# A change to a kernel

A Trainium2 kernel in raw Bass. Each change is traced through the code before it is run; then its result is given, and at the end why.

## The inputs

The reference program's inputs, by name, type and shape:

~~~text
x: float32 [8, 128, 128]
ctx_1024: float32 [8, 77, 128]
mask_1x1xSxS2_bk1: bool [1, 1, 128, 77]
L0_attn_ln_gamma: float32 [128]
L0_attn_ln_beta: float32 [128]
L0_attn_w_qkv: float32 [128, 384]
L0_attn_b_qkv: float32 [384]
L0_attn_w_out: float32 [128, 128]
L0_attn_b_out: float32 [128]
L0_xattn_Wq: float32 [128, 128]
L0_xattn_Wkv: float32 [128, 256]
L0_xattn_Wp: float32 [128, 128]
L0_xattn_bp: float32 [128]
L0_xattn_ln_g: float32 [8]
L0_xattn_ln_b: float32 [8]
L0_ffn_gate_w: float32 [8, 128]
L0_ffn_down_w: float32 [8, 64, 128]
L0_ffn_down_b: float32 [8, 64]
L0_ffn_up_w: float32 [8, 128, 64]
L0_ffn_up_b: float32 [8, 128]
L1_attn_ln_w: float32 [128]
L1_attn_ln_b: float32 [128]
L1_attn_r_w1: float32 [128, 64]
L1_attn_r_b1: float32 [64]
L1_attn_r_w2: float32 [64, 1]
L1_attn_r_b2: float32 [1]
L1_attn_Wq: float32 [128, 128]
L1_attn_bq: float32 [128]
L1_attn_Wk: float32 [128, 128]
L1_attn_bk: float32 [128]
L1_attn_Wv: float32 [128, 128]
L1_attn_bv: float32 [128]
L1_attn_Wo: float32 [128, 128]
L1_attn_bo: float32 [128]
L1_attn_in_w: float32 [128, 512]
L1_attn_conv_w: float32 [256, 4]
L1_attn_conv_b: float32 [256]
L1_attn_xproj_w: float32 [256, 40]
L1_attn_dt_w: float32 [8, 256]
L1_attn_dt_b: float32 [256]
L1_attn_A_log: float32 [256, 16]
L1_attn_Dp: float32 [256]
L1_attn_out_w: float32 [256, 128]
L1_xattn_W_q: float32 [128, 128]
L1_xattn_W_k: float32 [128, 128]
L1_xattn_W_v: float32 [128, 128]
L1_xattn_W_o: float32 [128, 128]
L1_ffn_gate_w: float32 [128, 8]
L1_ffn_Wg: float32 [8, 128, 256]
L1_ffn_Wu: float32 [8, 128, 256]
L1_ffn_Wd: float32 [8, 256, 128]
~~~

## The kernel

This version passes the check below. Parts that the changes do not touch are left out, as marked.

~~~python
from contextlib import ExitStack
import math
import numpy as np
import concourse.bass as bass
from concourse import mybir
F32 = mybir.dt.float32
BF16 = mybir.dt.bfloat16
U8 = mybir.dt.uint8
ALU = mybir.AluOpType
ACT = mybir.ActivationFunctionType
AX = mybir.AxisListType
B, T, D = 8, 128, 128
H, HD = 16, 8
G = 4
J = H // G
NU = B * G
NC = 77
VW = 32
HB = B // 2
E0, BN = 8, 64
KSEL = T // 4
TS = T - KSEL
DC, DS, DTR = 4, 16, 8
DIN = 2 * D
NH = DIN // 128
# ... lines 26 to 30 left out
class Ring:
    def __init__(self, banks, full, copied, jobs):
        self.banks, self.full, self.copied, self.jobs = banks, full, copied, jobs
        self.index = {name: n for n, name in enumerate(jobs)}
        self.filled = self.emptied = 0
    def fill(self, pe, name):
        n, size = self.filled, len(self.banks)
        assert self.jobs[n] == name, (self.jobs[n], name)
        if n >= size:
            pe.wait_ge(self.copied, n - size + 1)
        self.filled += 1
        return self.banks[n % size]
    def take(self, reader, name):
        n = self.emptied
        assert self.jobs[n] == name, (self.jobs[n], name)
        reader.wait_ge(self.full, n + 1)
        self.emptied += 1
        return self.banks[n % len(self.banks)]
    def wait_copied(self, eng, *names):
        eng.wait_ge(self.copied, max(self.index[n] for n in names) + 1)
    def drain(self, pe):
        if self.filled:
            pe.wait_ge(self.copied, self.filled)
# ... lines 54 to 62 left out
class Attention:
    def __init__(self, sem, name, nk, scale, kM, V, Wo, XB, Xout, masked=False):
        self.nk, self.scale, self.kM, self.V = nk, scale, kM, V
# ... lines 66 to 94 left out
ACT_JOBS = (["ctxT.0", "ctxT.1", "x0T.0", "x0T.1", "q1.0", "k1.0", "q1.1", "k1.1"]
            + ["x1T.0", "down3T", "up3T", "gate3T", "x1T.1", "k2.0", "k2.1", "q2T.0", "q2T.1"]
            + ["x2T.0"] + [f"hid.{t}.{c}" for c in range(2) for t in range(4)]
            + ["xnT.0", "xnT.1", "router.0", "router.1", "srow.0", "srow.1", "W5T", "xprojT", "Wdt.0", "Wdt.1", "k5.0", "k5.1", "v5.0", "v5.1", "xpT.0", "xpT.1"]
            + ["qa", "ka", "permT.0", "permT.1"] + [f"conv.{h}.{c}" for h in range(2) for c in range(2)]
            + [f"delta.{h}.{c}" for h in range(2) for c in range(2)] + [f"z.{h}.{c}" for h in range(2) for c in range(2)]
# ... lines 101 to 107 stand in the diff
        _build(nc, ctx, a, out)
def _build(nc, ctx, a, out):
    def sb(name, shape, dt=F32):
        return ctx.enter_context(nc.sbuf_tensor(name, shape, dt))
    def sem(name):
        return ctx.enter_context(nc.semaphore(name))
    PS = ctx.enter_context(nc.psum_tensor("PS", [128, 8, 512], F32))
    ident = sb("ident", [128, 128])
    identb = sb("identb", [128, 128], BF16)
    before = sb("before", [128, 128])
    after = sb("after", [128, 128])
    colnum = sb("colnum", [128, 128])
# ... lines 120 to 128 stand in the diff
    table_out = sb("table_out", [128, 8])
    gamma1 = sb("gamma1", [128, 1]); beta1 = sb("beta1", [128, 1])
    Wqkv1 = sb("Wqkv1", [128, 3 * D]); bqk1 = sb("bqk1", [128, 2]); bv1 = sb("bv1", [128, D])
    Wo1 = sb("Wo1", [128, D]); bo1 = sb("bo1", [128, D])
    Wq2 = sb("Wq2", [128, D]); Wkv2 = sb("Wkv2", [128, 2 * D]); Wp2 = sb("Wp2", [128, D]); bp2 = sb("bp2", [128, D])
# ... lines 134 to 152 left out
    inw4 = sb("inw4", [128, 2 * DIN]); convw = sb("convw", [128, DIN, DC]); convb = sb("convb", [128, NH])
    convin = sb("convin", [128, DC, DIN])
    xprojT = sb("xprojT", [DTR, NH, 128])
    Wdt = sb("Wdt", [128, NH, DIN])
    xproj = sb("xproj", [128, NH, DTR + 2 * DS]); dtw = sb("dtw", [DTR, DIN]); dtb = sb("dtb", [128, NH])
    Alog = sb("Alog", [128, NH, DS]); Aneg = sb("Aneg", [128, NH, DS]); Dp = sb("Dp", [128, NH])
    outw4 = sb("outw4", [128, NH, D])
    gate6 = sb("gate6", [128, E1])
    X = [sb(f"X{i}", [128, B, D]) for i in range(2)]
    XH = sb("XH", [128, B, D])
    XB = sb("XB", [128, B, D])
    xT = sb("xT", [128, B, T])
    ctxT = sb("ctxT", [128, B, NC])
    qT = sb("qT", [128, B, T])
    big = sb("big", [128, J * B * T + B * H * VW])
    kM1 = big[:, 0:J * B * T].rearrange("p (j b t) -> p j b t", j=J, b=B)
    V1 = big[:, J * B * T:].rearrange("p (b h w) -> p b h w", b=B, h=H)
    kM2 = sb("kM2", [128, J, B, NC]); V2full = sb("V2", [128, B * H * VW]); V2 = V2full[0:NC].rearrange("p (b h w) -> p b h w", b=B, h=H)
    kM5 = sb("kM5", [128, J, B, NC]); V5 = sb("V5", [NC, B, H, VW])
    mb1 = sb("mb1", [128, J]); sc2 = sb("sc2", [128, J]); sh2 = sb("sh2", [128, J]); mb4 = sb("mb4", [128, J])
    qc = sb("qc", [128, B, D]); sq = sb("sq", [128, B, D])
# ... lines 174 to 176 left out
    att = sb("att", [128, 2 * H * T])
    PT = att[:].rearrange("p (i g j t) -> p i g j t", i=2, g=G, j=J)
    mxp = sb("mxp", [128, 3, G, 32]); negsel = sb("negsel", [128, J, T], BF16); selc = sb("selc", [128, J])
# ... lines 180 to 188 left out
    dring = Ring([4, 5, 6, 7], sem("dve_bank_full"), sem("dve_bank_copied"), DVE_JOBS)
# ... lines 190 to 192 left out
    def event(name):
        if name not in ev:
            ev[name] = sem(name)
        return ev[name]
# ... lines 197 to 211 left out
    loads = {
# ... lines 213 to 236 left out
        "bc4": [(posbias[TS:T, :], row(a["L1_attn_bo"], KSEL))],
        "ssm": [(inw4[:], a["L1_attn_in_w"]),
                (convw[:], a["L1_attn_conv_w"].rearrange("(o n) c -> o n c", o=1).to_broadcast([128, DIN, DC])),
                (convb[:], a["L1_attn_conv_b"].rearrange("(h p) -> p h", p=128)),
                (xproj[:], a["L1_attn_xproj_w"].rearrange("(h p) n -> p h n", p=128)),
# ... lines 242 to 255 left out
    W768 = B * TS
    du = untransposed[:].rearrange("p (h n) -> p h n", h=NH)
    xc = V2full[:, 0:NH * W768].rearrange("p (h n) -> p h n", h=NH)
    zs = V2full[:, NH * W768:2 * NH * W768].rearrange("p (h n) -> p h n", h=NH)
    delta = big[:, 0:2 * W768].rearrange("p (h n) -> p h n", h=NH)
    def spare(t):
        return t[:].rearrange("p b d -> p (b d)")[:, 0:W768]
# ... lines 263 to 276 stand in the diff
    sp_relu = big[:, 8 * W768:10 * W768].rearrange("p (h n) -> p h n", h=NH)
    PADT = DC - 1 + T
    xpT = sb("xpT", [128, B, PADT])
    hrT = big[0:D // 2, 2 * B * T:3 * B * T].rearrange("p (b t) -> p b t", b=B)
    Srow = big[:, 0:B * T].rearrange("p (b t) -> p b t", b=B)
    scol = sb("scol", [128, B]); gt = big[:, B * T:2 * B * T].rearrange("p (b t) -> p b t", b=B); eq = V2full[:, 2 * NH * W768:2 * NH * W768 + B * T].rearrange("p (b t) -> p b t", b=B)
    rank = sb("rank", [128, B]); ties = sb("ties", [128, B]); sel = sb("sel", [128, B]); unsel = sb("unsel", [128, B]); cumU = sb("cumU", [128, B])
    pos = sb("pos", [128, B]); posa = sb("posa", [128, B])
    Perm = gt; PermT = eq
    qTa = ctxT[:].rearrange("p b t -> p (b t)")[:, 0:B * KSEL].rearrange("p (b k) -> p b k", b=B); kMa = att[:, 1536:1536 + J * B * KSEL].rearrange("p (j b k) -> p j b k", j=J, b=B); va = R[:, 0:2, :]
    Pa = convw[:].rearrange("p n c -> p (n c)").rearrange("p (n k) -> p n k", k=KSEL)
    PaT = XB[:].rearrange("p b d -> p (b d)").rearrange("p (n k) -> p n k", k=KSEL)
    mxa = sb("mxa", [128, 2 * H]); sma = sb("sma", [128, 2 * H])
# ... lines 290 to 299 stand in the diff
    g8 = sb("g8", [8, 8]); m8 = sb("m8", [8, 1]); c8 = sb("c8", [8, 8]); t64 = sb("t64", [8, 8, 8]); e64 = sb("e64", [8, 8, 8])
    r8 = sb("r8", [8, 8]); cT = sb("cT", [128, 8]); cexp = sb("cexp", [128, 4, B])
    aff = sb("aff", [128, B, E1]); am = sb("am", [128, B])
    hidE = [big[:, i * NI * B * T:(i + 1) * NI * B * T].rearrange("p (i n) -> p i n", i=NI) for i in range(2)]
    Wg6 = V2full[:, 0:E1 * IW].rearrange("p (e n) -> p e n", e=E1)
    Wu6 = V2full[:, E1 * IW:2 * E1 * IW].rearrange("p (e n) -> p e n", e=E1)
    Wd6 = big[:, 2 * NI * B * T:2 * NI * B * T + E1 * NI * D].rearrange("p (e n) -> p e n", e=E1 * NI)
    silu6 = [kM2flat[:, i * 512:(i + 1) * 512] for i in range(4)]
    block = ctx.enter_context(nc.Block())
    @block.sync
    def _(sp):
# ... lines 311 to 316 stand in the diff
        sp.dma_start(Wd6, a["L1_ffn_Wd"].rearrange("e (i p) d -> p (e i) d", p=128)).then_inc(experts_loaded, 16)
        for c in range(2):
            sp.wait_ge(event("out_ready"), c + 1)
            sp.dma_start(out.rearrange("b t d -> t b d")[:, c * HB:(c + 1) * HB, :],
                         X[0][:, c * HB:(c + 1) * HB, :]).then_inc(stored, 16)
        sp.wait_ge(stored, 32)
    @block.gpsimd
    def _(pool):
        P_ = nc.gpsimd
        def step(ins):
            pool.wait_ge(pool_step.sem, pool_step.then(ins))
        def affine(t, op, pattern, multiplier=1):
            return P_.affine_select(out=t, in_=t, compare_op=op, fill=1.0, base=0, pattern=pattern,
                                    channel_multiplier=multiplier)
        P_.memset(ident[:], 0.0)
        P_.memset(neg_half[:], -0.5)
        P_.memset(half_bh[:], -0.5)
        P_.memset(upb3[:], 0.0).then_inc(event("upb_zero"), 1)
        step(P_.memset(eps_col[:], EPS))
        affine(ident[:], ALU.not_equal, [[-1, 128]]).then_inc(const_ready, 1)
        pool.wait_ge(const_ready, 1)
# ... lines 338 to 344 stand in the diff
        affine(identb[:], ALU.not_equal, [[-1, 128]])
        affine(before[:], ALU.is_ge, [[1, 128]], -1)
        affine(after[:], ALU.is_ge, [[-1, 128]])
        affine(earlier[:], ALU.is_ge, [[-1, 8], [1, 8]], 0)
        def value_ones(*values):
            for v in values:
                ins = P_.memset(v[:, :, :, HD:VW], 0.0)
            step(ins)
            for v in values:
                ins = P_.memset(v[:, :, :, HD:HD + 1], 1.0)
            ins.then_inc(event("v_ones"), 1)
        powers = Count(ln_rstd)
        def rstds():
            for c in range(2):
                pool.wait_ge(ln_var, powers.n + 1)
                h = slice(c * HB, (c + 1) * HB)
                powers.then(P_.tensor_tensor(out=rstd[:, h], in0=ve[:, h], in1=neg_half[:], op=ALU.pow))
        def attention_pool(at, later=None):
            for b in range(B):
                pool.wait_ge(at.eps_ready, b + 1)
                P_.tensor_tensor(out=rstd[:, b:b + 1], in0=ve[:, b:b + 1], in1=neg_half[:, 0:1], op=ALU.pow)\
# ... lines 366 to 368 left out
        def wide(bias):
            return bias[:].rearrange("p (o n) -> p o n", o=1).to_broadcast([128, B, D])
        rstds()
        P_.iota(colnum[:], pattern=[[1, 128]], base=0, channel_multiplier=0, allow_small_or_imprecise_dtypes=True)
        P_.iota(slot_base[:], pattern=[[0, 1]], base=TS, channel_multiplier=1, allow_small_or_imprecise_dtypes=True)
        P_.memset(xpT[:, :, 0:DC - 1], 0.0)
# ... lines 375 to 382 stand in the diff
            dring.wait_copied(pool, "kv.3")
            P_.tensor_tensor(out=sq[0:NC], in0=qc[0:NC], in1=qc[0:NC], op=ALU.mult).then_inc(event("k_sq"), 1)
        k_parts = iter(K_PARTS)
        def key_rstds():
# ... lines 387 to 390 left out
            P_.tensor_tensor(out=hr1[0:NC, n], in0=hvar[0:NC, n], in1=half_bh[0:NC, 0:n.stop - n.start], op=ALU.pow)\
                .then_inc(event("k_rstd"), 1)
        def residual1():
            loaded(pool, "x0", "x1", "a1")
            step(P_.tensor_tensor(out=XB[:], in0=X[0][:], in1=X[0][:], op=ALU.add))
            P_.tensor_tensor(out=XB[:], in0=XB[:], in1=wide(bo1), op=ALU.add).then_inc(at1.xb_ready, 1)
        def residual2():
            loaded(pool, "l2")
            P_.tensor_tensor(out=XB[:], in0=X[1][:], in1=wide(bp2), op=ALU.add).then_inc(at2.xb_ready, 1)
# ... lines 400 to 405 left out
        pool.wait_ge(aring.full, aring.index["k2.1"] + 1)
        P_.tensor_tensor(out=sq[:, 0:HB], in0=qc[:, 0:HB], in1=qc[:, 0:HB], op=ALU.mult).then_inc(event("q_sq"), 1)
        pool.wait_ge(at1.x_ready, B)
        residual2()
# ... lines 410 to 418 stand in the diff
            pool.wait_ge(event("ve4_ready"), c + 1)
            P_.tensor_tensor(out=rstd4[:, h], in0=ve4[:, h], in1=neg_half[:], op=ALU.pow).then_inc(event("rstd4_ready"), 1)
        for c in range(2):
            h = slice(c * HB, (c + 1) * HB)
            P_.tensor_tensor(out=rstd[:, h], in0=ve[:, h], in1=neg_half[:], op=ALU.pow).then_inc(event("rstd3_ready"), 1)
        pool.wait_ge(event("equal_scores"), 1)
        P_.tensor_tensor(out=eq, in0=eq, in1=before[:].rearrange("p (o t) -> p o t", o=1).to_broadcast([128, B, T]),
# ... lines 426 to 429 left out
        P_.tensor_tensor(out=qGa, in0=qTa.rearrange("p (o b) k -> p o b k", o=1).to_broadcast([128, G, B, KSEL]),
                         in1=groupmask[:].rearrange("p (g o q) -> p g o q", o=1, q=1).to_broadcast([128, G, B, KSEL]),
                         op=ALU.mult).then_inc(event("qa_copies"), 1)
        aring.wait_copied(pool, "conv.1.1")
        for h in range(NH):
            P_.tensor_scalar(out=xD[:, h * W768:(h + 1) * W768], in0=xc[:, h, :], scalar1=Dp[:, h:h + 1], scalar2=None,
# ... lines 436 to 446 stand in the diff
        rstds()
    @block.scalar
    def _(act):
        A_ = nc.scalar.activation
        def step(ins):
            act.wait_ge(act_step.sem, act_step.then(ins))
        def copy_out(name, dst, view, func=ACT.Identity, **kw):
            A_(dst, view(aring.take(act, name)), func, **kw).then_inc(aring.copied, 1)
        def masked(name, dst, view, scale, shift):
            i = aring.take(act, name)
            for j in range(J):
                ins = A_(dst(j), view(i), ACT.Identity, scale=scale[:, j:j + 1],
                         **({"bias": shift[:, j:j + 1]} if shift is not None else {}))
            ins.then_inc(aring.copied, 1)
# ... lines 461 to 466 left out
        def attention_scalar(at, between):
            nk = at.nk
            for i in range(-2, B + 4):
                if 0 <= i - 1 < B:
# ... lines 471 to 473 left out
                    A_(outT[:], bank4(6), ACT.Copy).then_inc(at.outT_copied, 1)
                if -1 <= i < B + 2:
                    lo, hi = (0 if i + 1 < B else T), (2 * T if i >= 2 else T)
                    act.wait_ge(at.flipped_ready, i + 2)
                    A_(flipped[:, i % 2, lo:hi], PS[:, 7, lo:hi], ACT.Copy).then_inc(at.flipped_copied, 1)
                if 0 <= i < B:
                    if i >= 2:
                        act.wait_ge(at.pv_done, i - 1)
                    for g in range(G):
                        act.wait_ge(at.shifted_ready, G * i + g + 1)
                        A_(PT[0:nk, i % 2, g], bank4(at.bank(("exp", i), g), nk), ACT.Exp, scale=at.scale)\
# ... lines 485 to 488 left out
        def table(func):
            k = next(tables)
            A_(table_out[:, k:k + 1], eps_col[:], func)
# ... lines 492 to 517 left out
        A_(hr0[:], hss[:], ACT.Sqrt, scale=1.0 / HD, bias=eps_col[:]).then_inc(event("q_std"), 1)
# ... lines 519 to 524 left out
        A_(g8[:], g8[:], ACT.Exp).then_inc(event("gate3_exp"), 1)
# ... lines 526 to 535 left out
        copy_out("xprojT", xprojT[:], lambda i: PS[0:DTR, i, 0:NH * 128].rearrange("p (h n) -> p h n", h=NH))
        for h in range(NH):
            copy_out(f"Wdt.{h}", Wdt[:, h, :], lambda i: PS[:, i, 0:DIN])
# ... lines 539 to 543 left out
        for c in range(2):
            copy_out(f"xpT.{c}", xpT[:, c * HB:(c + 1) * HB, DC - 1:], bank4, scale=lnwb4[:, 0:1], bias=lnwb4[:, 1:2])
# ... lines 546 to 551 left out
        W384 = HB * TS
        def conv_silu(h, c):
            copy_out(f"conv.{h}.{c}", xc[:, h, c * W384:(c + 1) * W384], lambda i: PS[:, i, 0:W384], ACT.Silu,
# ... lines 555 to 557 left out
        A_(Pa, Pa, ACT.Exp, scale=1 / math.sqrt(HD)).then_inc(event("pa_exp"), 1)
        loaded(act, "ssm")
        A_(Aneg[:], Alog[:], ACT.Exp).then_inc(event("a_exp"), 1)
# ... lines 561 to 563 left out
        for h in range(NH):
            for c in range(2):
                i = aring.take(act, f"delta.{h}.{c}")
                w = slice(c * W384, (c + 1) * W384)
                A_(sp_abs[:, h, w], PS[:, i, 0:W384], ACT.Abs, bias=dtb[:, h:h + 1])
                A_(sp_relu[:, h, w], PS[:, i, 0:W384], ACT.Relu, bias=dtb[:, h:h + 1]).then_inc(aring.copied, 1)
            act.wait_ge(aring.copied, aring.emptied)
            A_(sp_exp[:, h, :], sp_abs[:, h, :], ACT.Exp, scale=-1.0).then_inc(event("sp_exp"), 1)
        for h in range(NH):
            act.wait_ge(event("sp_exp"), h + 1)
            A_(sp_log[:, h, :], sp_exp[:, h, :], ACT.Ln, bias=1.0).then_inc(event("sp_log"), 1)
        table(ACT.Exp)
        for h in range(NH):
            for c in range(2):
                copy_out(f"z.{h}.{c}", zs[:, h, c * W384:(c + 1) * W384], lambda i: PS[:, i, 0:W384], ACT.Copy)
        def decay(n):
            s, h = n // NH, n % NH
            if n < NH:
                act.wait_ge(event("delta_ready"), n + 1)
            if n >= NDA:
                act.wait_ge(event("h_ready"), n - NDA + 1)
# ... lines 585 to 602 stand in the diff
        for c in range(2):
            copy_out(f"q5.{c}", half(qT, c), bank4)
        attention_scalar(at5, {B: lambda: copy_out("x5T.0", half(xT, 0), bank4)})
        for k in range(E1 * NI * 2):
            if k == NI * 2:
                dring.wait_copied(act, "logits6")
                A_(aff[:], aff[:], ACT.Exp).then_inc(event("aff_exp"), 1)
# ... lines 610 to 612 left out
            A_(silu6[k % 4], PS[:, k % 2, :], ACT.Silu).then_inc(event("silu_ready"), 1)
    @block.vector
    def _(dve):
        V_ = nc.vector
        def step(ins):
            dve.wait_ge(dve_step.sem, dve_step.then(ins))
        def take(name):
            return dring.take(dve, name)
# ... lines 621 to 633 left out
        def norm_apply(src, dst, done, c):
            norm_apply.taken += 1
            dve.wait_ge(ln_rstd, norm_apply.taken)
            for b in range(c * HB, (c + 1) * HB):
                ins = V_.tensor_scalar(dst[:, b, :], src[:, b, :], mv[:, b, 0:1], rstd[:, b:b + 1],
                                       ALU.subtract, ALU.mult)
            ins.then_inc(event(done), 1)
        norm_apply.taken = 0
        def centre(W, k):
            w = W.rearrange("p (h d) -> p h d", h=H)
            step(V_.tensor_reduce(wmean[:, k, :], w, axis=AX.X, op=ALU.add))
            step(V_.tensor_scalar(wmean[:, k, :], wmean[:, k, :], 1.0 / HD, None, ALU.mult))
            return V_.tensor_tensor(w, w, wmean[:, k, :].rearrange("p (h o) -> p h o", o=1).to_broadcast([128, H, HD]),
                                    ALU.subtract)
        def head_sums(rows, squares, sums):
            dve.wait_ge(event(squares), 1)
            V_.tensor_reduce(hss[0:rows], sq[0:rows].rearrange("p b (h d) -> p (b h) d", d=HD), axis=AX.X,
# ... lines 651 to 659 left out
        def attention_vector(at, between):
            nk = at.nk
            def maximum(b, g):
# ... lines 663 to 665 left out
                V_.tensor_reduce(mxp[:, b % 3, g, 0:J],
                                 PS[:, at.bank(("max", b), g), 0:J * nk].rearrange("p (j k) -> p j k", j=J),
                                 axis=AX.X, op=ALU.max).then_inc(at.max_ready, 1)
            def remainder(b, k):
# ... lines 670 to 674 left out
                V_.tensor_tensor(mxp[:, b % 3, :, J * (k + 1):J * (k + 2)], whole, upper(mxp)[:, b % 3, :, J * k:J * (k + 1)],
                                 ALU.subtract).then_inc(at.part_ready, 1)
            o = PS[:, 6, :].rearrange("p (h w) -> p h w", h=H)
            for i in range(-2, B + 4):
# ... lines 679 to 719 left out
                if left:
                    dve.wait_ge(at.rstd_ready, b + 1)
                    V_.tensor_scalar(at.Xout[:, b, :], R[:, b, :], mv[:, b, 0:1], rstd[:, b:b + 1],
                                     ALU.subtract, ALU.mult).then_inc(at.x_ready, 1)
# ... lines 724 to 752 left out
        for p in range(4):
            kv = PS[0:NC, take(f"kv.{p}"), :].rearrange("p (b n) -> p b n", b=2)
            V_.tensor_copy(qc[0:NC, 2 * p:2 * p + 2, :], kv[:, :, 0:D])
            V_.tensor_copy(V2[:, 2 * p:2 * p + 2, :, 0:HD], kv[:, :, D:2 * D].rearrange("p b (h d) -> p b h d", h=H))\
                .then_inc(dring.copied, 1)
        for c in range(2):
            i = take(f"v1.{c}")
            V_.tensor_tensor(V1[:, c * HB:(c + 1) * HB, :, 0:HD],
                             bank4(i).rearrange("p b (h d) -> p b h d", h=H),
                             bv1[:].rearrange("p (o h d) -> p o h d", o=1, h=H).to_broadcast([128, HB, H, HD]),
                             ALU.add).then_inc(dring.copied, 1)
# ... lines 764 to 783 left out
        for c in range(2):
            V_.tensor_copy(half(qc, c), bank4(take(f"q2.{c}"))).then_inc(dring.copied, 1)
        dring.wait_copied(dve, "q2.1")
        dve.wait_ge(aring.full, aring.index["k2.1"] + 1)
# ... lines 788 to 797 left out
        for c in range(2):
            if c:
                V_.tensor_copy(half(xT, 1), bank4(take("x2T.1"))).then_inc(dring.copied, 1)
                dve.wait_ge(dring.copied, dring.emptied)
# ... lines 802 to 807 left out
        V_.tensor_scalar(g8[:], PS[0:8, i, 0:8], m8[:], 1.0 / T, ALU.subtract, ALU.mult).then_inc(dring.copied, 1)
# ... lines 809 to 825 left out
        V_.tensor_copy(cT[0:E0], PS[0:8, take("cT"), 0:8]).then_inc(dring.copied, 1)
        V_.tensor_copy(cexp[:], PS[:, take("cexp"), 0:4 * B].rearrange("p (t b) -> p t b", t=4)).then_inc(dring.copied, 1)
        dve.wait_ge(dring.copied, dring.emptied)
# ... lines 829 to 834 left out
        for c in range(2):
            h = slice(c * HB, (c + 1) * HB)
            V_.tensor_tensor(half(R, c), half(X[0], c), bank4(take(f"up.{c}")), ALU.add).then_inc(dring.copied, 1)
            dve.wait_ge(dring.copied, dring.emptied)
# ... lines 839 to 846 left out
        for c in range(2):
            dve.wait_ge(event("rstd4_ready"), c + 1)
            for b in range(c * HB, (c + 1) * HB):
                ins = V_.tensor_scalar(XH[:, b, :], R[:, b, :], mv[:, b, 0:1], rstd4[:, b:b + 1], ALU.subtract, ALU.mult)
            ins.then_inc(event("xh4"), 1)
        for c in range(2):
            dve.wait_ge(event("rstd3_ready"), c + 1)
            for b in range(c * HB, (c + 1) * HB):
                V_.tensor_scalar(X[1][:, b, :], R[:, b, :], mv[:, b, 0:1], rstd[:, b:b + 1], ALU.subtract, ALU.mult)
        aring.wait_copied(dve, "srow.1")
        V_.tensor_copy(scol[:], PS[:, take("scol"), 0:B]).then_inc(dring.copied, 1)
        dve.wait_ge(dring.copied, dring.emptied)
        V_.tensor_tensor(eq, Srow, wide(scol[:], [128, B, T]), ALU.is_equal).then_inc(event("equal_scores"), 1)
        step(V_.tensor_tensor(gt, Srow, wide(scol[:], [128, B, T]), ALU.is_gt))
        step(V_.tensor_reduce(rank[:], gt, axis=AX.X, op=ALU.add))
        dve.wait_ge(event("equal_earlier"), 1)
        step(V_.tensor_reduce(ties[:], eq, axis=AX.X, op=ALU.add))
# ... lines 864 to 866 left out
        i = take("cumU")
        V_.tensor_copy(cumU[:], PS[:, i, 0:B])
        V_.tensor_scalar(posa[:], PS[:, i, 0:B], -2.0, slot_base[:], ALU.mult, ALU.add).then_inc(dring.copied, 1)
        dve.wait_ge(dring.copied, dring.emptied)
        step(V_.tensor_tensor(posa[:], posa[:], sel[:], ALU.mult))
        step(V_.tensor_tensor(pos[:], cumU[:], posa[:], ALU.add))
        V_.tensor_tensor(Perm, colnum[:].rearrange("p (o t) -> p o t", o=1).to_broadcast([128, B, T]),
# ... lines 874 to 876 left out
        V_.tensor_tensor(va, PS[:, take("va"), 0:256].rearrange("p (b n) -> p b n", b=2),
                         bv4[:].rearrange("p (o n) -> p o n", o=1).to_broadcast([128, 2, D]), ALU.add)\
            .then_inc(dring.copied, 1)
        dve.wait_ge(event("sa_ready"), 1)
        Sa = PS[:, 4:8, 0:256].rearrange("p g (n k) -> p g n k", k=KSEL)
        step(V_.tensor_reduce(mxa[:].rearrange("p (g n) -> p g n", g=G), Sa, axis=AX.X, op=ALU.max))
        for g in range(G):
            ins = V_.tensor_tensor(Pa[:, 8 * g:8 * g + 8, :], Sa[:, g], wide(mxa[:, 8 * g:8 * g + 8], [128, 8, KSEL]),
                                   ALU.subtract)
        ins.then_inc(event("pa_shifted"), 1)
        dve.wait_ge(event("pa_exp"), 1)
        step(V_.tensor_reduce(sma[:], Pa, axis=AX.X, op=ALU.add))
        step(V_.reciprocal(sma[:], sma[:]))
# ... lines 890 to 904 stand in the diff
            dve.wait_ge(event("sp_exp"), h + 1)
            step(V_.tensor_scalar(sp_abs[:, h, :], sp_exp[:, h, :], 1.0, -1.0, ALU.add, ALU.add))
            step(V_.tensor_tensor(sp_abs[:, h, :], sp_exp[:, h, :], sp_abs[:, h, :], ALU.subtract))
            step(V_.tensor_tensor(sp_relu[:, h, :], sp_abs[:, h, :], sp_relu[:, h, :], ALU.add))
            if h == 0:
                dve.wait_ge(event("oa_ready"), 1)
                for n in range(2):
                    ins = V_.tensor_tensor(oa_heads[:, 16 * n:16 * n + 16, :].rearrange("p (c j) q -> p c j q", c=4),
                                           PS[:, 4:8, n * 128:(n + 1) * 128].rearrange("p c (j q) -> p c j q", j=J),
                                           headmask[:].rearrange("p (a j b) -> p a j b", a=1, b=1).to_broadcast([128, 4, J, KSEL]),
                                           ALU.mult)
                ins.then_inc(event("oa_masked"), 1)
# ... lines 917 to 921 left out
        for h in range(NH):
            dve.wait_ge(event("delta_ready"), h + 1)
            V_.tensor_tensor(du[:, h, :], delta[:, h, :], xc[:, h, :], ALU.mult).then_inc(event("du_ready"), 1)
        def scan(m):
            dve.wait_ge(event("dBu_ready"), m + 1)
            dve.wait_ge(event("dA_ready"), m + 1)
            if m >= NHS:
# ... lines 929 to 954 stand in the diff
            n = slice(512 * k, 512 * k + 512)
            dve.wait_ge(event("hC_used"), NH * (DS - 1) + (1 if k == 0 else NH))
            V_.tensor_tensor(xc_flat[:, n], PSflat[:, n], zs_flat[:, n], ALU.mult).then_inc(event("y_gated"), 1)
        loaded(dve, "bc4")
        for c in range(2):
            V_.tensor_tensor(dpos[TS:T, c * HB:(c + 1) * HB, :],
                             PS[TS:T, take(f"dposA.{c}"), :].rearrange("p (b n) -> p b n", b=HB),
                             posbias[TS:T, :].rearrange("p (o n) -> p o n", o=1).to_broadcast([KSEL, HB, D]),
                             ALU.add).then_inc(dring.copied, 1)
        for c in range(2):
            V_.tensor_copy(dpos[0:TS, c * HB:(c + 1) * HB, :],
                           PS[0:TS, take(f"dposS.{c}"), :].rearrange("p (b n) -> p b n", b=HB)).then_inc(dring.copied, 1)
        for c in range(2):
            i = take(f"dl.{c}")
            V_.scalar_tensor_tensor(half(R, c), half(X[1], c), 2.0, bank4(i), ALU.mult, ALU.add).then_inc(dring.copied, 1)
            dve.wait_ge(dring.copied, dring.emptied)
# ... lines 971 to 975 left out
        V_.tensor_copy(half(xT, 1), bank4(take("x5T.1"))).then_inc(dring.copied, 1)
        dve.wait_ge(at5.x_ready, B)
        for e in range(E1 + 1):
# ... lines 979 to 988 left out
            if e == 0:
                i = take("logits6")
                lg = PS[:, i, 0:B * E1].rearrange("p (b e) -> p b e", b=B)
                step(V_.tensor_reduce(am[:], lg, axis=AX.X, op=ALU.max))
                V_.tensor_tensor(aff[:], lg, wide(am[:], [128, B, E1]), ALU.subtract).then_inc(dring.copied, 1)
                dve.wait_ge(dring.copied, dring.emptied)
                dve.wait_ge(event("aff_exp"), 1)
                step(V_.tensor_reduce(am[:], aff[:], axis=AX.X, op=ALU.add))
# ... lines 997 to 1015 left out
    def _(pe):
        M_ = nc.tensor.matmul
        def fill(ring, name):
            return ring.fill(pe, name)
# ... lines 1020 to 1023 left out
        def transposes(name, srcs, rows, cols, ring=aring):
# ... lines 1025 to 1027 left out
            ins.then_inc(ring.full, 1)
        def product(ring, name, lhsT, rhs, rows=128, cols=512):
            i = fill(ring, name)
            M_(PS[0:rows, i, 0:cols], lhsT, rhs, start=True, stop=True).then_inc(ring.full, 1)
        def row_products(ring, name, lhsTs, rhs, rows=128, width=D):
# ... lines 1033 to 1035 left out
            ins.then_inc(ring.full, 1)
        def transposed_half(stage, c, X_, ready, per_half, ring=aring):
            pe.wait_ge(ready, per_half * (c + 1))
# ... lines 1039 to 1042 left out
        def attention_tensor(at, between):
            nk = at.nk
            aring.drain(pe)
            dring.drain(pe)
# ... lines 1047 to 1171 left out
        nc.tensor.transpose(PS[0:8, i, 0:8], c8[:], ident[0:8, 0:8]).then_inc(dring.full, 1)
# ... lines 1173 to 1176 left out
        ins.then_inc(dring.full, 1)
        hidden(1, (2, 3))
        for c in range(2):
# ... lines 1180 to 1187 left out
            ins.then_inc(dring.full, 1)
# ... lines 1189 to 1200 left out
        ins.then_inc(dring.full, 1)
# ... lines 1202 to 1205 left out
        for h in range(NH):
            ins = nc.tensor.transpose(PS[0:DTR, i, h * 128:(h + 1) * 128], xproj[:, h, 0:DTR], ident[:])
        ins.then_inc(aring.full, 1)
        aring.wait_copied(pe, "xprojT")
        for h in range(NH):
            product(aring, f"Wdt.{h}", xprojT[:, h, :], dtw[:], cols=DIN)
# ... lines 1212 to 1215 left out
        product(dring, "cumU", after[:], unsel[:], cols=B)
# ... lines 1217 to 1219 left out
        for c in range(2):
            i = fill(aring, f"xpT.{c}")
            for b4 in range(HB):
                ins = M_(PS[:, i, b4 * T:(b4 + 1) * T], XH[:, c * HB + b4, :], Perm[:, c * HB + b4, :], start=True, stop=True)
            ins.then_inc(aring.full, 1)
# ... lines 1225 to 1227 left out
        W384 = HB * TS
        chosen = xpT[:, :, DC - 1 + TS:]
        product(aring, "qa", Wqkvo4[:, 0, :], chosen, cols=B * KSEL)
        product(aring, "ka", Wqkvo4[:, 1, :], chosen, cols=B * KSEL)
        i = fill(dring, "va")
        for b in range(B):
            n, c = b // 4, b % 4
            ins = M_(PS[32 * c:32 * c + 32, i, n * D:(n + 1) * D], chosen[:, b, :], Wqkvo4[:, 2, :], start=True, stop=True)
        ins.then_inc(dring.full, 1)
        for c in range(2):
            transposes(f"permT.{c}", [Perm[:, b, :] for b in range(c * HB, (c + 1) * HB)], 128, 128)
        def conv(h, c):
            i = fill(aring, f"conv.{h}.{c}")
            for j in range(DC):
                ins = M_(PS[:, i, 0:W384], convin[:, j, 128 * h:128 * h + 128],
                         xpT[:, c * HB:(c + 1) * HB, j:j + TS], start=(j == 0), stop=(j == DC - 1))
            ins.then_inc(aring.full, 1)
        conv(0, 0)
        dring.drain(pe)
        aring.wait_copied(pe, "ka")
        pe.wait_ge(event("qa_copies"), 1)
        for g in range(G):
            for b in range(B):
                n, c = b // 4, b % 4
                ins = M_(PS[32 * c:32 * c + 32, 4 + g, n * 128:(n + 1) * 128].rearrange("p (j k) -> p j k", j=J),
                         qGa[:, g, b, :], kMa[:, :, b, :], start=True, stop=True)
        ins.then_inc(event("sa_ready"), 1)
        conv(0, 1)
        for c in range(2):
# ... lines 1257 to 1267 stand in the diff
                i = fill(aring, f"delta.{h}.{c}")
                for k in range(NH):
                    ins = M_(PS[:, i, 0:W384], Wdt[:, k, 128 * h:128 * h + 128], xc[:, k, c * W384:(c + 1) * W384],
                             start=(k == 0), stop=(k == NH - 1))
                ins.then_inc(aring.full, 1)
        pe.wait_ge(event("paT"), 1)
        dring.drain(pe)
        for n in range(2):
            for c in range(4):
                r = slice(32 * c, 32 * c + 32)
                for g in range(G):
                    ins = M_(PS[32 * g:32 * g + 32, 4 + c, n * 128:(n + 1) * 128].rearrange("p (j q) -> p j q", j=J),
                             va[r, n, 32 * g:32 * g + 32], PaT[r, 8 * g + 4 * n:8 * g + 4 * n + 4, :], start=True, stop=True)
        ins.then_inc(event("oa_ready"), 1)
        for h in range(NH):
            for c in range(2):
# ... lines 1284 to 1310 stand in the diff
                pe.wait_ge(event("last_hC_ready"), 1)
# ... lines 1312 to 1332 stand in the diff
            i = fill(dring, f"dposA.{c}")
            for b4 in range(HB):
                ins = M_(PS[TS:T, i, b4 * D:(b4 + 1) * D], oaT[:, c, 32 * b4:32 * b4 + 32], Wqkvo4[:, 3, :],
                         start=True, stop=True)
            ins.then_inc(dring.full, 1)
        pe.wait_ge(event("y_gated"), 3)
        for c in range(2):
            i = fill(dring, f"dposS.{c}")
            for b4 in range(HB):
                b = c * HB + b4
                for h in range(NH):
                    ins = M_(PS[0:TS, i, b4 * D:(b4 + 1) * D], xc[:, h, b * TS:(b + 1) * TS], outw4[:, h, :],
                             start=(h == 0), stop=(h == NH - 1))
            ins.then_inc(dring.full, 1)
        for c in range(2):
            dring.wait_copied(pe, f"dposS.{c}")
            i = fill(dring, f"dl.{c}")
            for b4 in range(HB):
                b = c * HB + b4
                ins = M_(PS[:, i, b4 * D:(b4 + 1) * D], PermT[:, b, :], dpos[:, b, :], start=True, stop=True)
            ins.then_inc(dring.full, 1)
        x_transposed("x4T", X[0], event("x4"), 1)
        for c in range(2):
            aring.wait_copied(pe, f"x4T.{c}")
            product(aring, f"q5.{c}", W5T[:, 0, :], half(xT, c))
        def gate_up(e, c):
            for i in range(NI):
# ... lines 1360 to 1362 left out
                M_(PS[:, n % 2, :], Wg6[:, e, i * 128:(i + 1) * 128], half(xT, c), start=True, stop=True)\
# ... lines 1364 to 1366 left out
                M_(PS[:, 2 + n % 2, :], Wu6[:, e, i * 128:(i + 1) * 128], half(xT, c), start=True, stop=True)\
                    .then_inc(event("up_ready"), 1)
        def first_expert():
            pe.wait_ge(experts_loaded, 3 * 16)
            aring.drain(pe)
            gate_up(0, 0)
        pe.wait_ge(event("v_ones"), 3)
        attention_tensor(at5, {B: lambda: transposed_half("x5T", 0, X[1], at5.x_ready, HB), B + 2: first_expert})
        loaded(pe, "g6")
        transposed_half("x5T", 1, X[1], at5.x_ready, HB, dring)
        dring.wait_copied(pe, "x5T.1")
        gate_up(0, 1)
        row_products(dring, "logits6", [xT[:, b, :] for b in range(B)], gate6[:], width=E1)
# ... lines 1380 to 1390 left out
        for e in range(1, E1):
            for c in range(2):
                gate_up(e, c)
            if e == 1:
                dring.drain(pe)
# ... lines 1396 to 1422 left out
~~~

## The check

Each version is built for the chip and then run in the instruction-level simulator with its race detector on. The run must end, and the outputs must be finite and agree with the reference within bounds. A version can fail by a data race, a semaphore race, a deadlock, NaN or inf, wrong values, a read of memory that it has not written, or a refusal by the build. The simulator fills memory that was never written with NaN and refuses most reads of bytes that still belong to an earlier tile.

## Change 1, to the kernel above

~~~diff
--- before.py
+++ after.py
@@ -101,7 +101,7 @@
             + ["x4T.0", "x4T.1", "q5.0", "q5.1", "x5T.0"])
 DVE_JOBS = (["kv.0", "kv.1", "kv.2", "kv.3", "v1.0", "v1.1", "q2.0", "q2.1"]
             + ["x2T.1", "logits8", "cT", "cexp", "up.0", "up.1", "scol"]
-            + ["cumU", "va", "BC.0", "BC.1", "dposA.0", "dposA.1", "dposS.0", "dposS.1", "dl.0", "dl.1", "x5T.1", "logits6"])
+            + ["cumU", "va", "BT", "C.0", "C.1", "dposA.0", "dposA.1", "dposS.0", "dposS.1", "dl.0", "dl.1", "x5T.1", "logits6"])
 def build(nc, a, out):
     ctx = ExitStack()
     with ctx:
@@ -120,9 +120,8 @@
     slot_base = sb("slot_base", [128, 1])
     groupmask = sb("groupmask", [128, G])
     headmask = sb("headmask", [128, J])
-    part_pick = sb("part_pick", [96, 32], BF16)
     spread8 = sb("spread8", [E0, E0 * BN])
-    xprojBC = sb("xprojBC", [128, NH, 3 * 2 * DS])
+    BT = sb("BT", [128, NH * B * TS // 256, DS])
     earlier = sb("earlier", [8, 8, 8])
     neg_half = sb("neg_half", [128, HB])
     eps_col = sb("eps_col", [128, 1])
@@ -263,14 +262,19 @@
     dA = [big[:, (2 + i) * W768:(3 + i) * W768] for i in range(2)] + [spare(X[0])]
     PSflat = PS[:].rearrange("p k n -> p (k n)")
     ypieces = [(0, 0, 512), (0, 512, 768), (1, 0, 256), (1, 256, 768)]
-    SPREAD = 3
-    dBu = [PSflat[:, 5 * 512 + i * W768:5 * 512 + (i + 1) * W768] for i in range(2)]
+    dBu = [PSflat[:, (4 + 2 * i) * 512:(4 + 2 * i) * 512 + W768] for i in range(2)]
+    NK = W768 // 128
+    duT = big[:, 4 * W768:6 * W768].rearrange("p (k d) -> p k d", k=NK)
+    qTflat = qT[:].rearrange("p b t -> p (b t)")
+    scaled = [[att[:, 1536 + 256 * k:1536 + 256 * (k + 1)] for k in range(NK)],
+              [qTflat[:, 256 * k:256 * (k + 1)] for k in range(4)] + [att[:, 3072 + 256 * k:3072 + 256 * (k + 1)] for k in range(2)]]
     hst = [big[:, (6 + i) * W768:(7 + i) * W768] for i in range(2)] + [spare(sq)]
     hC = [big[:, (8 + i) * W768:(9 + i) * W768] for i in range(2)] + [spare(XB), spare(ctxN)]
     NDA, NDB, NHS, NHC = len(dA), len(dBu), len(hst), len(hC)
     kM2flat = kM2[:].rearrange("p j b n -> p (j b n)")
     xD = kM2flat[:, 0:2 * W768]
-    Csb = [kM2flat[:, 2 * W768:3 * W768], spare(XH)]
+    Csb = [kM2flat[:, 2 * W768:3 * W768], spare(XH), spare(xT)]
+    NCS = len(Csb)
     sp_abs = big[:, 2 * W768:4 * W768].rearrange("p (h n) -> p h n", h=NH)
     sp_exp = big[:, 4 * W768:6 * W768].rearrange("p (h n) -> p h n", h=NH)
     sp_log = big[:, 6 * W768:8 * W768].rearrange("p (h n) -> p h n", h=NH)
@@ -290,10 +294,8 @@
     oaT = R[:, 4:6, :]
     oa_heads = Pa
     qGa = att[:, 3072:4096].rearrange("p (g b k) -> p g b k", g=G, b=B)
-    Ebflat = att[0:96, 0:1536]
-    sqb = sq[0:96].rearrange("p b d -> p (b d)").bitcast(BF16)
-    BC, BC3 = Ebflat[:, 0:W768], Ebflat[:, W768:].bitcast(BF16)[:, 0:W768]
-    BCh, BCm = sqb[:, 0:W768], sqb[:, W768:2 * W768]
+    Crows = att[0:DS, 0:W768]
+    Cdram = nc.dram_tensor("Cdram", [DS, W768], F32, kind="Internal").ap()
     dpos = qc
     hid = big[:, 0:4 * B * T].rearrange("p (t n) -> p t n", t=4)
     pooledT = sb("pooledT", [128, B])
@@ -311,6 +313,13 @@
         load(sp, "x0", "ln1", "a1")
         sp.wait_ge(event("upb_zero"), 1)
         load(sp, "l2", "l3", "l4", "l5", "ssm", "bc4", "g6")
+        dring.wait_copied(sp, "C.1")
+        sp.dma_start(Cdram, Crows).then_inc(event("c_stored"), 16)
+        sp.wait_ge(event("c_stored"), 16)
+        for s in range(DS):
+            if s >= NCS:
+                sp.wait_ge(event("hC_ready"), NH * (s - NCS + 1))
+            sp.dma_start(Csb[s % NCS], Cdram[s:s + 1, :].to_broadcast([128, W768])).then_inc(event(f"C{s % NCS}_loaded"), 16)
         sp.wait_ge(dring.full, dring.index["dl.1"] + 1)
         sp.dma_start(Wg6, a["L1_ffn_Wg"].rearrange("e d n -> d e n")).then_inc(experts_loaded, 16)
         sp.dma_start(Wu6, a["L1_ffn_Wu"].rearrange("e d n -> d e n")).then_inc(experts_loaded, 16)
@@ -338,7 +347,6 @@
         P_.memset(identb[:], 0.0)
         P_.memset(before[:], 0.0)
         P_.memset(after[:], 0.0)
-        P_.memset(part_pick[:], 0.0)
         P_.memset(earlier[:], 0.0)
         P_.memset(mxp[:], 0.0).then_inc(event("mxp_zero"), 1)
         step(P_.memset(spread8[:], 1.0))
@@ -375,8 +383,6 @@
         P_.memset(cT[:], 0.0)
         P_.tensor_tensor(out=spread8[:].rearrange("p (e c) -> p e c", e=E0), in0=spread8[:].rearrange("p (e c) -> p e c", e=E0),
                          in1=ident[0:E0, 0:E0].rearrange("p (e o) -> p e o", o=1).to_broadcast([E0, E0, BN]), op=ALU.mult)
-        for k in range(3):
-            step(affine(part_pick[32 * k:32 * k + 32, :], ALU.not_equal, [[-1, 32]]))
         value_ones(V1)
         value_ones(V2)
         def key_squares():
@@ -410,9 +416,7 @@
         attention_pool(at2)
         loaded(pool, "ssm")
         for j in range(DC):
-            P_.tensor_tensor(out=convin[:, j, :], in0=inw4[:, 0:DIN], in1=convw[:, :, j], op=ALU.mult)
-        for k in range(3):
-            ins = P_.tensor_copy(xprojBC[:, :, 2 * DS * k:2 * DS * (k + 1)], xproj[:, :, DTR:])
+            ins = P_.tensor_tensor(out=convin[:, j, :], in0=inw4[:, 0:DIN], in1=convw[:, :, j], op=ALU.mult)
         ins.then_inc(event("ssm_weights"), 1)
         for c in range(2):
             h = slice(c * HB, (c + 1) * HB)
@@ -436,11 +440,11 @@
                              op0=ALU.mult).then_inc(event("xD_ready"), 1)
         for n in range(NH * DS - 1):
             s = n // NH
-            pool.wait_ge(event("c_copied"), s + 1)
+            pool.wait_ge(event(f"C{s % NCS}_loaded"), 16 * (s // NCS + 1))
             pool.wait_ge(event("h_ready"), n + 1)
             if n >= NHC:
                 pool.wait_ge(event("hC_used"), n - NHC + 1)
-            P_.tensor_tensor(out=hC[n % NHC], in0=hst[n % NHS], in1=Csb[s % 2], op=ALU.mult)\
+            P_.tensor_tensor(out=hC[n % NHC], in0=hst[n % NHS], in1=Csb[s % NCS], op=ALU.mult)\
                 .then_inc(event("hC_ready"), 1)
         rstds()
         attention_pool(at5)
@@ -585,18 +589,31 @@
             A_(dA[n % NDA].rearrange("p (b t) -> p b t", b=B)[:, :, 1:TS],
                delta[:, h, :].rearrange("p (b t) -> p b t", b=B)[:, :, 1:TS],
                ACT.Exp, scale=Aneg[:, h, s:s + 1]).then_inc(event("dA_ready"), 1)
-        for h in range(NH):
-            decay(h)
+        def scale(s):
+            if s == 0:
+                dring.wait_copied(act, "BT")
+                act.wait_ge(event("duT0_copied"), 1)
+                act.wait_ge(event("duT1_copied"), 1)
+            if s >= 2:
+                act.wait_ge(event("dBu_ready"), NH * (s - 1))
+            for k in range(NK):
+                ins = A_(scaled[s % 2][k], duT[:, k, :], ACT.Identity, scale=BT[:, k, s:s + 1])
+            ins.then_inc(event("scaled"), 1)
+        decay(0)
+        act.wait_ge(event("duT_ready"), 1)
+        A_(duT[:, :, 0:128], PSflat[:, 4 * 512:4 * 512 + W768].rearrange("p (k d) -> p k d", k=NK), ACT.Identity)\
+            .then_inc(event("duT0_copied"), 1)
+        decay(1)
+        scale(0)
+        decay(2)
+        scale(1)
         for s in range(DS):
-            if s + 1 < DS:
-                decay(NH * (s + 1))
-            act.wait_ge(event("c_ready"), s + 1)
-            if s >= 2:
-                act.wait_ge(event("hC_ready"), NH * (s - 1))
-            A_(Csb[s % 2].rearrange("p (c n) -> p c n", c=2), PS[:, SPREAD:SPREAD + 2, 0:W384], ACT.Copy)\
-                .then_inc(event("c_copied"), 1)
-            if s + 1 < DS:
-                decay(NH * (s + 1) + 1)
+            if NH * s + 3 < NH * DS:
+                decay(NH * s + 3)
+            if s + 2 < DS:
+                scale(s + 2)
+            if NH * s + 4 < NH * DS:
+                decay(NH * s + 4)
         A_(zs[:], zs[:], ACT.Silu).then_inc(event("z_ready"), 1)
         for c in range(2):
             copy_out(f"x4T.{c}", half(xT, c), bank4)
@@ -890,15 +907,9 @@
         step(V_.tensor_tensor(Pa, Pa, wide(sma[:], [128, 2 * H, KSEL]), ALU.mult))
         V_.transpose(PaT.rearrange("p n k -> p (n k)"), Pa.rearrange("p n k -> p (n k)")).then_inc(event("paT"), 1)
         W384 = HB * TS
-        for c in range(2):
-            V_.tensor_copy(BC[:, c * W384:(c + 1) * W384], PS[0:96, take(f"BC.{c}"), 0:W384]).then_inc(dring.copied, 1)
-        dve.wait_ge(dring.copied, dring.emptied)
-        step(V_.tensor_copy(BCh, BC))
-        V_.tensor_copy(BC3[0:32], BCh[0:32])
-        step(V_.tensor_tensor(BC, BC, BCh, ALU.subtract))
-        step(V_.tensor_copy(BCm, BC))
-        V_.tensor_copy(BC3[32:64], BCm[32:64])
-        V_.tensor_tensor(BC3[64:96], BC[64:96], BCm[64:96], ALU.subtract).then_inc(event("bc_parts"), 1)
+        V_.tensor_copy(BT[:].rearrange("p k s -> p (k s)"), PS[:, take("BT"), 0:NK * DS]).then_inc(dring.copied, 1)
+        for c in range(2):
+            V_.tensor_copy(Crows[:, c * W384:(c + 1) * W384], PS[0:DS, take(f"C.{c}"), 0:W384]).then_inc(dring.copied, 1)
         dve.wait_ge(event("a_exp"), 1)
         V_.tensor_scalar(Aneg[:], Aneg[:], -1.0, None, ALU.mult)
         for h in range(NH):
@@ -929,26 +940,21 @@
                 dve.wait_ge(event("hC_ready"), m - NHS + 1)
             V_.tensor_tensor_scan(hst[m % NHS], dA[m % NDA], dBu[m % NDB], 0.0, ALU.mult, ALU.add)\
                 .then_inc(event("h_ready"), 1)
-        for s in range(DS):
-            dve.wait_ge(event("b_ready"), s + 1)
-            for h in range(NH):
-                n = NH * s + h
-                if s == 0:
-                    dve.wait_ge(event("du_ready"), h + 1)
-                if n >= NDB:
-                    dve.wait_ge(event("h_ready"), n - NDB + 1)
-                V_.tensor_tensor(dBu[n % NDB].rearrange("p (c n) -> p c n", c=2),
-                                 du[:, h, :].rearrange("p (c n) -> p c n", c=2),
-                                 PS[:, SPREAD:SPREAD + 2, 0:W384], ALU.mult).then_inc(event("dBu_ready"), 1)
-            for h in range(NH):
-                scan(NH * s + h)
+        dve.wait_ge(event("duT_ready"), 2)
+        V_.tensor_copy(duT[:, :, 128:256], PSflat[:, 6 * 512:6 * 512 + W768].rearrange("p (k d) -> p k d", k=NK))\
+            .then_inc(event("duT1_copied"), 1)
+        for n in range(NH * DS):
+            scan(n)
+            if n == 8:
+                dve.wait_ge(event("oa_masked"), 1)
+                V_.tensor_reduce(oaT.rearrange("p n (c q) -> p (n c) q", c=4),
+                                 oa_heads.rearrange("p (b j) q -> p b q j", j=J), axis=AX.X,
+                                 op=ALU.add).then_inc(event("oaT_ready"), 1)
         n = NH * DS - 1
-        dve.wait_ge(event("c_copied"), DS)
+        dve.wait_ge(event(f"C{(DS - 1) % NCS}_loaded"), 16 * ((DS - 1) // NCS + 1))
         dve.wait_ge(event("h_ready"), n + 1)
         dve.wait_ge(event("hC_used"), n - NHC + 1)
-        V_.tensor_tensor(hC[n % NHC], hst[n % NHS], Csb[(DS - 1) % 2], ALU.mult).then_inc(event("last_hC_ready"), 1)
-        V_.tensor_reduce(oaT.rearrange("p n (c q) -> p (n c) q", c=4), oa_heads.rearrange("p (b j) q -> p b q j", j=J),
-                         axis=AX.X, op=ALU.add).then_inc(event("oaT_ready"), 1)
+        V_.tensor_tensor(hC[n % NHC], hst[n % NHS], Csb[(DS - 1) % NCS], ALU.mult).then_inc(event("last_hC_ready"), 1)
         dve.wait_ge(event("z_ready"), 1)
         xc_flat, zs_flat = (t.rearrange("p h n -> p (h n)") for t in (xc, zs))
         for k in range(3):
@@ -1257,11 +1263,17 @@
             conv(1, c)
         aring.wait_copied(pe, "conv.1.1")
         pe.wait_ge(event("pa_shifted"), 1)
+        i = fill(dring, "BT")
+        for k in range(NK):
+            for h in range(NH):
+                ins = M_(PS[:, i, k * DS:(k + 1) * DS], xc[:, h, k * 128:(k + 1) * 128], xproj[:, h, DTR:DTR + DS],
+                         start=(h == 0), stop=(h == NH - 1))
+        ins.then_inc(dring.full, 1)
         for c in range(2):
             w = slice(c * W384, (c + 1) * W384)
-            i = fill(dring, f"BC.{c}")
+            i = fill(dring, f"C.{c}")
             for h in range(NH):
-                ins = M_(PS[0:96, i, 0:W384], xprojBC[:, h, :], xc[:, h, w], start=(h == 0), stop=(h == NH - 1))
+                ins = M_(PS[0:DS, i, 0:W384], xproj[:, h, DTR + DS:], xc[:, h, w], start=(h == 0), stop=(h == NH - 1))
             ins.then_inc(dring.full, 1)
         for h in range(NH):
             for c in range(2):
@@ -1284,27 +1296,23 @@
                 product(aring, f"z.{h}.{c}", inw4[:, DIN + 128 * h:DIN + 128 * h + 128],
                         xpT[:, c * HB:(c + 1) * HB, DC - 1:DC - 1 + TS], cols=W384)
         pe.wait_ge(event("oa_masked"), 1)
-        pe.wait_ge(event("bc_parts"), 1)
         def y_piece(h, lo, hi):
             return PSflat[:, h * W768 + lo:h * W768 + hi]
         def y_start():
             pe.wait_ge(event("xD_ready"), NH)
             for k in range(3):
                 M_(PS[:, k, :], ident[:], xD[:, k * 512:(k + 1) * 512], start=True, stop=False)
-        def spread_B(s):
-            if s:
-                pe.wait_ge(event("c_copied"), s)
-            spread(DS * 0 + s, "b_ready")
-        def spread_C(s):
-            pe.wait_ge(event("dBu_ready"), NH * (s + 1))
-            spread(DS * 1 + s, "c_ready")
-        def spread(r, ready):
-            for c in range(2):
-                ins = M_(PS[:, SPREAD + c, 0:W384], part_pick[:, r:r + 1].to_broadcast([96, 128]),
-                         BC3[:, c * W384:(c + 1) * W384], start=True, stop=True)
-            ins.then_inc(event(ready), 1)
-        def accumulate(s, h):
-            n = NH * s + h
+        def inputs(n):
+            s, h = n // NH, n % NH
+            pe.wait_ge(event("scaled"), s + 1)
+            if n >= NDB:
+                pe.wait_ge(event("h_ready"), n - NDB + 1)
+            for k in range(NK):
+                ins = nc.tensor.transpose(dBu[n % NDB][:, 128 * k:128 * (k + 1)],
+                                          scaled[s % 2][k][:, 128 * h:128 * (h + 1)], ident[:])
+            ins.then_inc(event("dBu_ready"), 1)
+        def accumulate(n):
+            h = n % NH
             if n < NH * DS - 1:
                 pe.wait_ge(event("hC_ready"), n + 1)
             else:
@@ -1312,21 +1320,26 @@
             for k, lo, hi in ypieces:
                 if k == h:
                     ins = M_(y_piece(h, lo, hi), ident[:], hC[n % NHC][:, lo:hi], start=False,
-                             stop=(s == DS - 1 and (h, lo) != (0, 512)))
+                             stop=(n // NH == DS - 1 and (h, lo) != (0, 512)))
             ins.then_inc(event("hC_used"), 1)
         aring.drain(pe)
-        for s in range(DS):
-            spread_B(s)
-            if s == 0:
-                y_start()
-            else:
-                accumulate(s - 1, 0)
-            spread_C(s)
-            if s:
-                accumulate(s - 1, 1)
+        dring.drain(pe)
         for h in range(NH):
-            accumulate(DS - 1, h)
-        pe.wait_ge(event("c_copied"), DS)
+            pe.wait_ge(event("du_ready"), h + 1)
+            for k in range(NK):
+                ins = nc.tensor.transpose(PSflat[:, (4 + 2 * h) * 512 + 128 * k:(4 + 2 * h) * 512 + 128 * (k + 1)],
+                                          du[:, h, 128 * k:128 * (k + 1)], ident[:])
+            ins.then_inc(event("duT_ready"), 1)
+        y_start()
+        pe.wait_ge(event("duT0_copied"), 1)
+        inputs(0)
+        pe.wait_ge(event("duT1_copied"), 1)
+        for n in range(1, NH * DS):
+            inputs(n)
+            if n >= 3:
+                accumulate(n - 3)
+        for n in range(NH * DS - 3, NH * DS):
+            accumulate(n)
         pe.wait_ge(event("h_ready"), NH * DS)
         pe.wait_ge(event("oaT_ready"), 1)
         for c in range(2):
~~~

### Trace

1. The hunks, in order.
- DVE_JOBS: "BC.0","BC.1" become "BT","C.0","C.1".
- Tensors: `part_pick` and `xprojBC` go; `BT` [128,6,16] comes.
- Views: `dBu` moves to banks 4-5 and 6-7; `duT` is big[4W:6W] with W=768; `scaled` lies in att and qT; `Csb` gains `spare(xT)`.
- `Crows` is att[0:16,0:768]; `Cdram` is a DRAM tensor [16,768].
- SP: one store, then 16 broadcast loads with `c_stored` and `C0..C2_loaded`.
- Pool: two memset/select and copy blocks go; the hC loop waits on `C*_loaded`.
- ACT: `scale(s)`, the duT0 copy, a new decay order; the Csb copy goes.
- DVE: BT and C copies, the duT1 copy, 32 scans, oaT at n=8; the B products go.
- PE: BT and C matmuls, du transposes, `inputs(n)`, `accumulate(n-3)`; the spreads go.

2. Ring positions. Eight jobs end at q2.1; x2T.1 is 8, scol 14, cumU 15, va 16, BT 17 (bank 5), C.0 18 (6), C.1 19 (7), dposA.0 20 (4). PE fills and DVE takes follow BT, C.0, C.1. Could BT overwrite Sa in banks 4-7 while DVE reads it? PE waits `pa_shifted` first, and that is incremented by the last Sa reader, after the stepped max reduction. Fills wait copied 14, 15, 16; va raised it to 17. The oa products follow `dring.drain(pe)`, copied >= 20. The assertions and counts agree.

3. BT matmul. `xc[:, h, k*128:(k+1)*128]` is stationary, so rows are 128 tokens; `xproj[:, h, DTR:DTR+DS]` gives 16 columns. Six groups share bank 5, 96 columns. Does a later `start=True` damage an earlier group? The Trainium skill's PSUM page says the flag clears bits, not data, and harms groups that are still open. Here each k closes its two h matmuls before the next k starts. NK = 768/128 = 6, and BT's middle dim is 2*8*96//256 = 6. C writes 16 rows and 384 columns from `xproj[:, h, DTR + DS:]`, the last 16 of 40 columns.

4. C through DRAM. SP waits copied for C.1 (20), so both halves of Crows are written; the store increments `c_stored`, and SP waits 16 before any load. That is the completion wait the DMA page asks for. Each load takes row s, 768 fp32, to 128 partitions. Load 0 increments C0, 1 C1, 2 C2, and 3 C0 again. Can C0 loads share the semaphore in flight? Load 3 waits `hC_ready` >= 2; pool's hC 0 and 1 came after `C0_loaded` >= 16, so load 0 had landed. Load 8 (C2) waits 12: hC 0..11, s up to 5, the previous slot user. Load 15 waits 26, covering s=12, slot 0. DVE's last product waits 16*(15//3+1)=96, six loads: 0,3,6,9,12,15. No partial-count ambiguity and no overwrite of a live slot.

5. Are the first three destinations free? XH is read by PE for xpT, before C.1 on PE, and matmuls complete in order. kM2flat[1536:2304] fits in 4*8*77=2464, and xD ends at 1536. xT is the new one: the printed uses are x2T before, then x4T after `x4`. Reads of xT in the intermediate router and FFN products stand in lines left out; the printed PE order puts those stages before C.1. The x4T writes need dl and hence all accumulations, so pool has finished with Csb[2]. No printed line reads xT in between.

6. duT overlay. big[4W:6W] is also sp_exp. The duT0 copy writes columns 0:128 of every 256-block, touching both h halves. Is sp_exp of h=1 still being read? DVE reads it in a `step`ped subtraction in the h loop, which precedes the du loop; PE's first transpose waits `du_ready`, and ACT waits `duT_ready`. ACT's own Ln reads stand earlier, before the z copies, and this copy's wait on `duT_ready` follows their `sp_log` increments through DVE's `delta_ready` and `du_ready`. DVE's duT1 copy comes after `duT_ready` 2, hence after du[1], which needs `delta_ready` 2; its producer is in left-out lines but depends on sp_log of h=1. The overlay holds as far as printed. Regions for dA (2W,3W), hst (6W,7W) and hC (8W,9W) do not touch duT.

7. Layout. du[:, h, 128k..] transposes to columns 128k of banks 4-5 (h=0) or 6-7 (h=1); k=4 begins at offset 512, a bank boundary, so no transpose straddles. duT[:, k, 128h..] then holds tokens on partitions and d on columns. `scale=BT[:, k, s:s+1]` is per token. The return transpose takes columns 128h and writes 128 tokens, so dBu is du times B, with h and k right. All are fp32 with fp32 `ident`.

8. scaled buffers. scaled[0] is att 1536..3072; scaled[1] is qT 0..1024 plus att 3072..3584. kMa (att 1536..2560) and qGa (3072..4096) were read by PE before `sa_ready`. Crows ends at 768. q5 writes qT after x4T. For reuse, scale(s) waits `dBu_ready` >= 2(s-1): scale(2) waits 2, which covers n=0 and 1, the readers of scaled[0]; scale(15) waits 28, covering n=26,27 of s=13. PE waits `scaled` >= s+1.

9. PSUM banks. PE writes h=1 into 6-7 while ACT reads 4-5. inputs(0) writes 4-5 after `duT0_copied`; inputs(1) writes 6-7 after `duT1_copied`. inputs(2) waits h_ready 1, so scan 0 has left banks 4-5; inputs(31) waits 30. While scan n reads one pair, PE fills the other. y lives in banks 0-2, drained by `aring.drain(pe)`. No pair of engines meets in a bank. dposA follows `h_ready` 32.

10. Deadlock, first trips. ACT: decay(0), duT0 copy, decay(1), then scale(0) waits duT1_copied, which DVE gives after duT_ready 2 with no scan in front. PE: both transposes, y_start on xD, inputs(0) after scaled 1, inputs(1), inputs(2) after scan 0, inputs(3) after scan 1, then accumulate(0). Scan 3 waits hC_ready 1; pool's hC 0 needs only C0_loaded and h_ready 1. hC 4 waits hC_used 1, given by accumulate(0). ACT at s=0: decay(3) waits h_ready 1, scale(2) waits dBu_ready 2, decay(4) waits h_ready 2. All earlier items.

11. Middle and end. At n=16 inputs waits h_ready 15; scan 14 needs hC_ready 12, and hC 11 needs hC_used 8; PE has issued accumulate(12) only if hC 12 exists, which needs hC_used 9. ACT at s=7: decay(17) waits h_ready 15, scale(9) waits dBu_ready 16, decay(18) waits 16; scan 15 needs decay(15), issued at s=6. At the end, accumulate 29 and 30 use pool's hC, and 31 waits `last_hC_ready`; DVE waits hC_used 28, which accumulate(27) gives in the loop. SP's waits of at most 26 are met out of pool's 31. No cycle.

12. Remaining. oaT at n=8 waits a DVE event that precedes the scans, writes R[:,4:6], and PE waits oaT_ready before dposA. `ssm_weights` is still incremented once, now on the j=3 product. hC_used order 0..31 keeps the `y_gated` waits of 31 and 32 right. SBUF shrinks: 64+768 bytes go, 384 come. Whether `kind="Internal"` with `.ap()` is accepted rests on the builder; no printed line contradicts it.

13. Weighing. No fault was found. The riskiest new access is the DMA into `spare(xT)`, closed by `dring.wait_copied(sp, "C.1")` after all earlier PE products; some early xT readers are unprinted. The next risk is duT over sp_exp, closed by `act.wait_ge(event("duT_ready"), 1)`. The forecast is a pass.

Verdict before the run: it passes the check (chance of passing: 84 in 100).

### Result

The version passed the check. It also gave the right result on a Trainium2 chip.

## Why change 1 passed

A near version failed with a semaphore race:

~~~text
SemaphoreRace: Pool (I-270) waits for semaphore $187 c_copied >= 16, which can be met by SP (I-103) (incremented it to 16) and also by SP (I-105) (incremented it to 48): on hardware the wait may pass after either.
~~~

From that version to this one:

~~~diff
--- before.py
+++ after.py
@@ -320,5 +320,5 @@
             if s >= NCS:
                 sp.wait_ge(event("hC_ready"), NH * (s - NCS + 1))
-            sp.dma_start(Csb[s % NCS], Cdram[s:s + 1, :].to_broadcast([128, W768])).then_inc(event("c_copied"), 16)
+            sp.dma_start(Csb[s % NCS], Cdram[s:s + 1, :].to_broadcast([128, W768])).then_inc(event(f"C{s % NCS}_loaded"), 16)
         sp.wait_ge(dring.full, dring.index["dl.1"] + 1)
         sp.dma_start(Wg6, a["L1_ffn_Wg"].rearrange("e d n -> d e n")).then_inc(experts_loaded, 16)
@@ -441,5 +441,5 @@
         for n in range(NH * DS - 1):
             s = n // NH
-            pool.wait_ge(event("c_copied"), 16 * (s + 1))
+            pool.wait_ge(event(f"C{s % NCS}_loaded"), 16 * (s // NCS + 1))
             pool.wait_ge(event("h_ready"), n + 1)
             if n >= NHC:
@@ -952,5 +952,5 @@
                                  op=ALU.add).then_inc(event("oaT_ready"), 1)
         n = NH * DS - 1
-        dve.wait_ge(event("c_copied"), 16 * DS)
+        dve.wait_ge(event(f"C{(DS - 1) % NCS}_loaded"), 16 * ((DS - 1) // NCS + 1))
         dve.wait_ge(event("h_ready"), n + 1)
         dve.wait_ge(event("hC_used"), n - NHC + 1)
~~~

The easiest place to break was the completion count of the row loads. SP issues loads 0, 1 and 2 with no wait between them, because `if s >= NCS` holds only from `s = 3`.

The line that keeps this right is `.then_inc(event(f"C{s % NCS}_loaded"), 16)`, one semaphore per `Csb` slot. The next load on a semaphore is ordered too: load 3 waits `hC_ready` >= 2. Pool raises that count only after its own waits on `C0_loaded` >= 16, so load 0 has fully landed and both products of row 0 are done. The last reader, on DVE, waits for 96 on `C0_loaded`, met by loads 0, 3, 6, 9, 12 and 15.

The near version put all sixteen loads on `c_copied`. Its message names Pool's wait for 16, SP I-103 taking the count to 16 and SP I-105 taking it to 48: likely the first and third loads. The deciding rule is in the Trainium skill's DMA page: a semaphore counts engines that finish independently, so increments of two DMAs in flight can mix to 16 before either has landed. The page asks for one semaphore per in-flight slot. The message agrees. A wrong value on the chip from that version: not run.

The trace in hindsight. The forecast was right. Step 4 decided it: it asked whether C0 loads share a semaphore in flight and closed that with load 3's wait on `hC_ready` >= 2. It did not say what a single shared semaphore would have done, which is the near version's fault. Step 5 (early xT readers) and step 6 (the producer of `delta_ready`) rested partly on left-out lines, and step 8 did not trace the earlier readers of qT. Step 12 left `kind="Internal"` to the builder. The pass settles that the build accepts it and that the checker found no conflict in those reused buffers; the chip run gave the right result.

To carry over. When a change streams rows through several buffers by DMA and waits for them one at a time, list which loads can be in flight together and check that each has its own completion semaphore, and that the next load on a semaphore is ordered after the wait on the previous one, or after the previous one's own increments.
